# A change to a kernel

A Trainium2 kernel in raw Bass. Each change is traced through the code before it is run; then its result is given, and at the end why.

## The inputs

The reference program's inputs, by name, type and shape:

~~~text
x: float32 [16, 100, 256]
ctx_1024: float32 [16, 361, 256]
g_xattn: float32 [2]
g_ffn: float32 [2]
L0_xattn_Wq: float32 [256, 256]
L0_xattn_bq: float32 [256]
L0_xattn_Wk: float32 [256, 256]
L0_xattn_bk: float32 [256]
L0_xattn_Wv: float32 [256, 256]
L0_xattn_bv: float32 [256]
L0_xattn_Wo: float32 [256, 256]
L0_xattn_bo: float32 [256]
L0_ffn_router_w: float32 [8, 256]
L0_ffn_w1: float32 [8, 1024, 256]
L0_ffn_b1: float32 [8, 1024]
L0_ffn_w2: float32 [8, 256, 1024]
L0_ffn_b2: float32 [8, 256]
L1_xattn_Wqkv: float32 [256, 768]
L1_xattn_bqkv: float32 [768]
L1_xattn_Wqkv_aux: float32 [256, 768]
L1_xattn_bqkv_aux: float32 [768]
L1_xattn_Wo: float32 [256, 256]
L1_xattn_bo: float32 [256]
L1_xattn_g: float32 [16]
L1_ffn_sW1: float32 [1, 256, 1024]
L1_ffn_sb1: float32 [1, 1024]
L1_ffn_sW2: float32 [1, 1024, 256]
L1_ffn_sb2: float32 [1, 256]
L1_ffn_rW1: float32 [15, 256, 512]
L1_ffn_rb1: float32 [15, 512]
L1_ffn_rW2: float32 [15, 512, 256]
L1_ffn_rb2: float32 [15, 256]
L1_ffn_gW: float32 [256, 15]
L1_ffn_gb: float32 [15]
~~~

## The kernel

This version passes the check below. Parts that the changes do not touch are left out, as marked.

~~~python
import math
from contextlib import ExitStack
from dataclasses import dataclass
from typing import Callable
import concourse.bass as bass
from concourse import mybir
F32 = mybir.dt.float32
F16 = mybir.dt.float16
BF16 = mybir.dt.bfloat16
I32 = mybir.dt.int32
U32 = mybir.dt.uint32
ACT = mybir.ActivationFunctionType
# ... lines 13 to 15 left out
P = 128
B, T, D = 16, 100, 256
S = 361
H, DH = 16, 16
KC = D // P
# ... lines 21 to 29 left out
def need(eng, sem, value):
    if not isinstance(value, int) or value > 0:
        eng.wait_ge(sem, value)
# ... lines 33 to 89 left out
class Pool:
    def __init__(self, nc, stage, at, spent=()):
        self.nc, self.stage, self.at = nc, stage, at
        self.spent, self.allocated, self.owned = list(spent), [], []
    def sb(self, name, shape, dt=F32):
        tile = self.nc.alloc_sbuf_tensor_at(f"{self.stage}_{name}", shape, dt, offset=self.at)
        self.at += -(-math.prod(shape[1:]) * BYTES[dt] // 32) * 32
        return tile
    def fresh(self, name):
        self.owned.append(self.nc.alloc_semaphore(f"{self.stage}_{name}"))
        return self.owned[-1]
    def sem(self, name):
        self.allocated.append(self.spent.pop(0) if self.spent else self.fresh(name))
        return self.allocated[-1]
# ... lines 104 to 120 left out
class Constants:
    def __init__(self, nc, m, g_xattn, g_ffn):
        self.ident = m.sb("ident", [P, P])
# ... lines 124 to 128 left out
    def build(self, pool):
        pool.memset(self.ident[:, :], 0.0).then_inc(self.zeroed, 1)
        pool.wait_ge(self.zeroed, 1)
        pool.affine_select(out=self.ident[:, :], in_=self.ident[:, :], compare_op=ALU.not_equal, fill=1.0,
# ... lines 133 to 141 left out
def attend0(nc, m, consts, psum, xs, prep, early, x_in, ctxT, Wq, bq, Wk, bk, Wv, bv, Wo, bo):
    ident, mhalf, tanhg = consts.ident, consts.mhalf, consts.tanhs[:, 0:1]
    GB, NG = 4, B // 4
# ... lines 145 to 197 left out
    def sync(sp):
# ... lines 199 to 205 left out
        def load_x(bs, loaded):
            at = slice(bs[0], bs[-1] + 1)
            sp.dma_start(xs[:, at, :], x_in[at].rearrange("b t d -> t b d")).then_inc(loaded, 16)
# ... lines 209 to 228 left out
    def gpsimd(pool):
# ... lines 230 to 253 left out
        def bias_x(b):
            pool.wait_ge(xhat_ready, b + 1)
            pool.wait_ge(scaled, 1)
            pool.tensor_tensor(xs[:, b, :], xs[:, b, :], bob[0:T, :], ALU.add).then_inc(x_biased, 1)
# ... lines 258 to 280 left out
    def vector(dve):
        measured = [0]
        def moments(bs):
            for b in bs:
                last = dve.bn_stats(stats[:, b, :], xs[:, b, :])
# ... lines 286 to 306 left out
        def normed(b):
            dve.wait_ge(newton_step, 4 * (GROUP_OF[b] + 1))
            need(dve, ready["xT"], b - 1)
            dve.tensor_scalar(xhat[b % 2][:, :], xs[:, b, :], mv[:, b, 0:1], rstd[:, b:b + 1],
# ... lines 311 to 339 left out
        def residual(t):
            dve.wait_ge(ready["out"], t + 1)
            dve.wait_ge(x_biased, t + 1)
            dve.scalar_tensor_tensor(out=xs[:, t, :], in0=ring_bank("out", t)[0:T, 0:D], scalar=tanhg[0:T, 0:1],
                                     in1=xs[:, t, :], op0=ALU.mult, op1=ALU.add).then_inc(x_ready, 1)
        dve.memset(vn[:, :, :, :], 0.0).then_inc(vn_zeroed, 1)
        dve.wait_ge(consts.built, 2)
        strips = ident[:, :].rearrange("p (r x) -> p r x", x=2 * DH)
        dve.tensor_reduce(own[:, 0:1], strips[:, :, 0:DH], XY, ALU.add)
        dve.tensor_reduce(own[:, 1:2], strips[:, :, DH:2 * DH], XY, ALU.add).then_inc(masks_set, 1)
        dve.tensor_copy(identb[:, :], ident[:, :]).then_inc(masks_set, 1)
# ... lines 351 to 369 left out
        dve.tensor_scalar(bob[:, :], bob[:, :], tanhg[:, 0:1], None, ALU.mult).then_inc(scaled, 1)
# ... lines 371 to 408 left out
    def scalar(act):
        def take_xT(b):
            act.wait_ge(ready["xT"], b + 1)
            need(act, ready["query"], b - 1)
            act.activation(xT[b % 2][:, :, :], ring_bank("xT", b)[:, 0:KC * T].rearrange("p (c t) -> p c t", c=KC), ACT.Copy).then_inc(taken["xT"], 1)
# ... lines 414 to 418 left out
        def take_q(b):
# ... lines 420 to 422 left out
            for i in range(KC):
                for a in range(2):
                    last = act.activation(qz[b % 2][:, i, a, :], ring_bank("query", b)[:, i * T:(i + 1) * T], ACT.Identity,
                                          bias=bqm[:, i, a:a + 1], scale=own[:, a:a + 1])
# ... lines 427 to 438 left out
        def take_o(t):
            act.wait_ge(ready["sum"], t + 1)
            need(act, ready["out"], t)
            act.activation(oT[:, :], ring_bank("sum", t)[:, 0:KC * T], ACT.Copy).then_inc(taken["sum"], 1)
# ... lines 443 to 475 left out
    def tensor(pe):
# ... lines 477 to 482 left out
        def transposes(b):
            bank = into("xT", b)
            pe.wait_ge(xhat_ready, b + 1)
            for c in range(KC):
                last = pe.transpose(bank[:, c * T:(c + 1) * T], xhat[b % 2][:, c * P:(c + 1) * P], ident[0:T, 0:T])
# ... lines 488 to 611 left out
        for name, at in ring[-2:]:
# ... lines 613 to 615 left out
class Early:
# ... lines 617 to 663 left out
    def scalar(self, act):
        act.wait_ge(self.rest_loaded, 16 * 7)
        act.activation(self.gexp[:, :], self.gexp[:, :], ACT.Exp, scale=-1.0).then_inc(self.gexp_ready, 1)
# ... lines 667 to 671 left out
    def vector(self, dve):
        own, rowsum, ident = self.own, self.rowsum, self.consts.ident
        strips = ident[:, :].rearrange("p (r x) -> p r x", x=32)
# ... lines 675 to 678 left out
        dve.tensor_reduce(self.lane[:, :], ident[:, :].rearrange("p (r m h) -> p h r m", m=8, h=4)[:, :, :, 0:2], XY, ALU.add).then_inc(self.masks_set, 1)
# ... lines 680 to 704 left out
def attend1(nc, m, consts, psum, xs, prep, early, fed, first, second):
    ident, mhalf, tanhg = consts.ident, consts.mhalf, consts.tanhs[:, 1:2]
    GB, NG = 4, B // 4
# ... lines 708 to 769 left out
    def gpsimd(pool):
# ... lines 771 to 774 left out
        def bias_x(b):
            pool.wait_ge(xhat_ready, b + 1)
            pool.wait_ge(bo_scaled, 1)
            pool.tensor_tensor(xs[:, b, :], xs[:, b, :], bob[0:T, :], ALU.add).then_inc(x_biased, 1)
# ... lines 779 to 805 left out
    def vector(dve):
        def moments(g):
            if g < 2:
                fed.summed(dve, g)
            for b in range(g * GB, (g + 1) * GB):
                last = dve.bn_stats(stats[:, b, :], xs[:, b, :])
# ... lines 812 to 830 left out
        def normed(b):
            dve.wait_ge(newton_step, 4 * (b // GB + 1))
            need(dve, ready["xT"], b - 1)
            dve.tensor_scalar(xhat[b % 2][:, :], xs[:, b, :], mv[:, b, 0:1], rstd[:, b:b + 1],
# ... lines 835 to 882 left out
        def residual(b):
            dve.wait_ge(ready["out"], b + 1)
            dve.wait_ge(x_biased, b + 1)
            dve.scalar_tensor_tensor(out=xs[:, b, :], in0=ring_bank("out", b)[0:T, 0:D], scalar=tanhg[0:T, 0:1],
                                     in1=xs[:, b, :], op0=ALU.mult, op1=ALU.add).then_inc(x_ready, 1)
# ... lines 888 to 946 left out
    def scalar(act):
# ... lines 948 to 952 left out
        def take_xT(b):
            act.wait_ge(ready["xT"], b + 1)
            need(act, ready["value_own"], b - NX + 1)
            act.activation(xT[b % NX][:, :, :], ring_bank("xT", b)[:, 0:KC * T].rearrange("p (c t) -> p c t", c=KC),
                           ACT.Copy).then_inc(taken["xT"], 1)
        def take_own(b):
# ... lines 959 to 962 left out
            for i in range(KC):
                for a in range(2):
                    act.activation(qz[b % NK][:, i, a, :], bank[:, i * T:(i + 1) * T], ACT.Identity, bias=bqm[:, i, a:a + 1], scale=own[:, a:a + 1])
# ... lines 966 to 980 left out
        def take_sum(b, i):
# ... lines 982 to 984 left out
            act.activation(osb[i][b % 2][:, :], ring_bank(name, b)[:, 0:HG * T], ACT.Copy).then_inc(taken[name], 1)
        def take_mixT(b):
            act.wait_ge(ready["mixT"], b + 1)
            need(act, ready["out"], b)
            act.activation(mixT[:, :, :], ring_bank("mixT", b)[:, 0:KC * T].rearrange("p (c t) -> p c t", c=KC), ACT.Copy).then_inc(taken["mixT"], 1)
# ... lines 990 to 1031 left out
    def tensor(pe):
# ... lines 1033 to 1044 left out
        def turn_max(b):
            bank = into("max", b)
            pe.wait_ge(max_done, (b + 1) * UNITS * HALVES)
            pe.transpose(bank[:, 0:T], negmax[b % 2][:, :], ident[0:T, 0:T]).then_inc(ready["max"], 1)
# ... lines 1049 to 1056 left out
        def turn_x(b):
            bank = into("xT", b)
            pe.wait_ge(xhat_ready, b + 1)
            for c in range(KC):
                last = pe.transpose(bank[:, c * T:(c + 1) * T], xhat[b % 2][:, c * P:(c + 1) * P], ident[0:T, 0:T])
# ... lines 1062 to 1125 left out
        def turn_sums(b, i):
# ... lines 1127 to 1129 left out
            for g_ in range(HG):
                last = pe.transpose(bank[0:T, g_ * P:(g_ + 1) * P], osb[i][b % 2][:, g_ * T:(g_ + 1) * T], ident[:, :])
# ... lines 1132 to 1151 left out
        def turn_mix(b):
            bank = into("mixT", b)
            pe.wait_ge(mix_ready, b + 1)
            for c in range(KC):
                last = pe.transpose(bank[:, c * T:(c + 1) * T], mix[:, c * P:(c + 1) * P], ident[0:T, 0:T])
# ... lines 1157 to 1225 left out
        for name, at in ring[-2:]:
# ... lines 1227 to 1231 left out
        self.eng, self.sem, self.n = eng, sem, 0
# ... lines 1233 to 1253 left out
    turn: Callable
    take_turn: Callable
    logits: Callable
    take_logits: Callable
    scale_bias: Callable
    scale_normed: Callable
    add_normed: Callable
    turn_taken: object
    logits_taken: object
    early_tensor: Callable = None
    early_scalar: Callable = None
def experts(nc, m, consts, psum, xs, name, x_out, router, router_b, pack1, pack2, b2, top, ff, shared):
    ident, mhalf, tanhg = consts.ident, consts.mhalf, consts.tanhs[:, 3:4] if shared else consts.tanhs[:, 2:3]
    N, GATHERS, SCATTERS = 3, 6, 4
    E = router.shape[1]
    TOK = B * T
    TILES = (TOK * top + E * (P - 1)) // P
    ALL = -(-TOK // P)
    NT = TILES
    FC = ff // P
    UNIT = 4
    U = FC // UNIT
    B1 = KC * ff
    GB, NG = 4, B // 4
    CB = top * B
    PAD_ROW = TOK * top
    BIG = -3.0e38
    xhat = m.sb("xhat", [T, B, D])
    xhd = nc.dram_tensor(f"{name}_normed", (TOK, D), F32).ap()
    ways = nc.dram_tensor(f"{name}_results", (PAD_ROW + TILES * P, D), F32).ap()
    stats, mv = m.sb("stats", [T, B, 6]), m.sb("mv", [T, B, 2])
    var, r0, newt, rstd = (m.sb(n, [T, B]) for n in ("var", "r0", "newt", "rstd"))
    rw, rb = m.sb("router", [P, KC, E]), m.sb("router_b", [P, E])
    tri, ones = m.sb("tri", [T, T]), m.sb("ones", [T, P])
    cols = m.sb("cols", [P, P])
    steps_of_p = m.sb("steps_of_p", [P, ALL])
    rev = m.sb("rev", [P, E])
    before = m.sb("before", [P, E, E])
    tok = m.sb("tok", [T, B])
    pad_row = m.sb("pad_row", [P, TILES])
    sel, key = m.sb("sel", [T, B, E]), m.sb("key", [T, B, E])
    w_loaded, consts_set, half_set, b2_loaded = (m.sem(n) for n in ("w_loaded", "consts_set", "half_set", "b2_loaded"))
    stats_ready, root_ready, newton_step = m.sem("stats_ready"), m.sem("root_ready"), m.sem("newton_step")
    xhat_ready, xhat_saved = m.sem("xhat_ready"), m.sem("xhat_saved")
    if shared:
        sw1_in, sb1_in, sw2_in, sb2_in = shared
        FS = sw1_in.shape[1] // P
        GT = GB * T
        sw = m.sb("sw", [P, KC * FS * P + FS * D])
        sw1 = sw[:, 0:KC * FS * P].rearrange("p (c f) -> p c f", c=KC)
# ... lines 1304 to 1309 stand in the diff
    else:
        xTr = [m.sb(f"xTr{i}", [P, KC, 2 * T]) for i in range(2)]
        b2all = m.sb("b2", [P, E, D])[:, :, :]
    turned, turn_taken, logits_ready, logits_taken = (m.sem(n) for n in ("turned", "turn_taken", "logits_ready", "logits_taken"))
    norm_steps = [0]
    def turned_in(i):
        return sxT[:, :, i * 2 * T:(i + 1) * 2 * T] if shared else xTr[i % 2][:, :, :]
    def norm_then(dve, instruction):
        instruction.then_inc(newton_step, 1)
        norm_steps[0] += 1
        dve.wait_ge(newton_step, norm_steps[0])
    def load(sp):
        sp.dma_start(rw[:, :, :], router.rearrange("(c p) e -> p c e", p=P)).then_inc(w_loaded, 16)
        if router_b is not None:
            sp.dma_start(rb[:, :], router_b.partition_broadcast(P)).then_inc(w_loaded, 16)
        if shared:
            sp.dma_start(sw1[:, :, :], sw1_in.rearrange("(c p) f -> p c f", p=P)).then_inc(sw_loaded, 16)
            with nc.allow_non_contiguous_dma("one bias a partition"):
                sp.dma_start(sb1[:, :], sb1_in.rearrange("(c p) -> p c", p=P)).then_inc(sw_loaded, 16)
            sp.dma_start(sw2[:, :, :], sw2_in.rearrange("(c p) d -> p c d", p=P)).then_inc(sw_loaded, 16)
            sp.dma_start(sb2[:, :], sb2_in.partition_broadcast(P)).then_inc(sw_loaded, 16)
        else:
            sp.dma_start(b2all, b2.partition_broadcast(P)).then_inc(b2_loaded, 16)
    def fill(pool):
        iota = pool.iota
        imprecise = dict(allow_small_or_imprecise_dtypes=True)
        pool.memset(ones[:, :], 1.0).then_inc(half_set, 1)
        pool.memset(before[:, :, :], 1.0).then_inc(half_set, 1)
        iota(cols[:, :], pattern=[[1, P]], base=0, channel_multiplier=0, **imprecise).then_inc(consts_set, 1)
        iota(steps_of_p[:, :], pattern=[[P, ALL]], base=0, channel_multiplier=0, **imprecise).then_inc(consts_set, 1)
        iota(rev[:, :], pattern=[[-1, E]], base=E, channel_multiplier=0, **imprecise).then_inc(consts_set, 1)
        iota(tok[:, :], pattern=[[T, B]], base=0, channel_multiplier=1, **imprecise).then_inc(consts_set, 1)
        iota(pad_row[:, :], pattern=[[P, TILES]], base=PAD_ROW + TOK, channel_multiplier=1, **imprecise).then_inc(consts_set, 1)
        pool.wait_ge(half_set, 2)
        pool.affine_select(out=tri[:, :], in_=ones[:, 0:T], compare_op=ALU.is_gt, fill=0.0, base=0,
                           pattern=[[1, T]], channel_multiplier=-1).then_inc(consts_set, 1)
        pool.affine_select(out=before[:, :, :], in_=before[:, :, :], compare_op=ALU.is_gt, fill=0.0, base=0,
                           pattern=[[1, E], [-1, E]], channel_multiplier=0).then_inc(consts_set, 1)
    def moments(dve, p):
        at = of_pair(p)
        for b in (2 * p, 2 * p + 1):
            last = dve.bn_stats(stats[:, b, :], xs[:, b, :])
        norm_then(dve, last)
        for b in (2 * p, 2 * p + 1):
            last = dve.bn_aggr(mv[:, b, :], stats[:, b, :])
        norm_then(dve, last)
        dve.tensor_scalar(var[:, at], mv[:, at, 1], EPS, None, ALU.add).then_inc(stats_ready, 1)
    def root(pool, p):
        at = of_pair(p)
        pool.wait_ge(stats_ready, p + 1)
        pool.tensor_tensor(r0[:, at], var[:, at], mhalf[0:T, :].to_broadcast([T, 2]), ALU.pow).then_inc(root_ready, 1)
    def normed(dve, p):
        at = of_pair(p)
# ... lines 1363 to 1365 left out
        norm_then(dve, dve.tensor_tensor(newt[:, at], newt[:, at], var[:, at], ALU.mult))
        norm_then(dve, dve.tensor_scalar(newt[:, at], newt[:, at], -0.5, 1.5, ALU.mult, ALU.add))
        norm_then(dve, dve.tensor_tensor(rstd[:, at], r0[:, at], newt[:, at], ALU.mult))
        for b in (2 * p, 2 * p + 1):
            dve.tensor_scalar(xhat[:, b, :], xs[:, b, :], mv[:, b, 0:1], rstd[:, b:b + 1],
                              ALU.subtract, ALU.mult).then_inc(xhat_ready, 1)
    def keep(sp, p):
        sp.wait_ge(xhat_ready, 2 * p + 2)
        sp.dma_start(xhd[2 * p * T:(2 * p + 2) * T].rearrange("(b t) d -> t b d", t=T), xhat[:, of_pair(p), :]).then_inc(xhat_saved, 16)
    def turn(pe, p, j, banks):
        pe.wait_ge(xhat_ready, 2 * p + 2)
        for c in range(KC):
            last = pe.transpose(banks[:, c, SPARE:SPARE + T], xhat[:, 2 * p + j, c * P:(c + 1) * P], ident[0:T, 0:T])
        last.then_inc(turned, 1)
    def take_turn(act, p, j, banks):
        act.wait_ge(turned, 2 * p + j + 1)
        if not shared:
            need(act, logits_ready, p - 1)
        act.activation(turned_in(p)[:, :, j * T:(j + 1) * T], banks[:, 0:KC, SPARE:SPARE + T], ACT.Copy).then_inc(turn_taken, 1)
    def logits(pe, p, bank):
        pe.wait_ge(w_loaded, 16 if router_b is None else 32)
        pe.wait_ge(turn_taken, 2 * p + 2)
        for j in range(2):
            for c in range(KC):
                last = pe.matmul(bank[0:T, SPARE + j * E:SPARE + (j + 1) * E], turned_in(p)[:, c, j * T:(j + 1) * T], rw[:, c, :],
                                 start=(c == 0), stop=(c == KC - 1))
        last.then_inc(logits_ready, 1)
    def take_logits(act, p, bank):
        act.wait_ge(logits_ready, p + 1)
        raw = sel if router_b is None else key
        act.activation(raw[:, of_pair(p), :], bank[0:T, SPARE:SPARE + 2 * E].rearrange("p (b e) -> p b e", e=E), ACT.Copy).then_inc(logits_taken, 1)
    def scale_bias(act):
        act.wait_ge(sw_loaded, 64)
        act.activation(sb2[:, :], sb2[:, :], ACT.Copy, scale=tanhg[:, 0:1]).then_inc(sb2_ready, 1)
    def scale_normed(act, p):
        act.wait_ge(xhat_ready, 2 * p + 2)
        need(act, base_step, 2 * (p - 1))
        act.activation(scaled_normed[p % 2][:, :, :], xhat[:, of_pair(p), :], ACT.Copy, scale=tanhg[0:T, 0:1]).then_inc(sx_ready, 1)
    def add_normed(pool, p):
        pool.wait_ge(sx_ready, p + 1)
        pool.tensor_tensor(xs[:, of_pair(p), :], xs[:, of_pair(p), :], scaled_normed[p % 2][:, :, :], ALU.add).then_inc(base_step, 1)
        pool.wait_ge(base_step, 2 * p + 1)
        pool.wait_ge(sb2_ready, 1)
        pool.tensor_tensor(xs[:, of_pair(p), :], xs[:, of_pair(p), :], sb2[0:T, :].unsqueeze(1).to_broadcast([T, 2, D]), ALU.add).then_inc(base_step, 1)
    prep = Prepared(load, fill, root, moments, normed, keep, turn, take_turn, logits, take_logits, scale_bias, scale_normed, add_normed,
                    turn_taken, logits_taken)
    def main(m, early=None):
        gates = m.sb("gates", [T, top, B])
        if shared:
# ... lines 1415 to 1420 stand in the diff
            parts = [m.sb(f"ways{i}", [T, GB, D])[:, :, :] for i in range(NG)]
            parts += [xhat[:, g * GB:(g + 1) * GB, :] for g in range(NG)]
        mask = m.sb("mask", [T, B, E])
        rowmax = m.sb("rowmax", [T, B])
        value = m.sb("value", [T, top, B])
        pick = m.sb("pick", [T, top, B, E])
        norm_sum, norm_rec = m.sb("norm_sum", [T, B]), m.sb("norm_rec", [T, B])
        picked = m.sb("picked", [T, top, B, E])
        rank, first = m.sb("rank", [T, CB]), m.sb("first", [T, CB])
        above = m.sb("above", [T, CB, ALL])
        tile_of, lane_of = m.sb("tile_of", [T, CB]), m.sb("lane_of", [T, CB])
        full = m.sb("full", [T, E, ALL])
        tiles_of, start, end = (m.sb(n, [T, E]) for n in ("tiles_of", "start", "end"))
        below = m.sb("below", [T, E, E])
        ranks = m.sb("ranks", [T, B, E])
        running = [m.sb(f"running{i}", [T, B, E]) for i in range(2)]
        in_tile = m.sb("in_tile", [T, CB, TILES], F16)
        tile_vals = m.sb("tile_vals", [T, CB, 2, TILES], F16)
        lane_at = m.at
        in_lane = m.sb("in_lane", [T, CB, P], F16)
        passed = m.sb("passed", [1, TILES, E])
        expert_f = m.sb("expert_f", [1, TILES])
        expert_of = m.sb("expert_of", [1, NT], I32)
        row_f, empty = m.sb("row_f", [P, TILES]), m.sb("empty", [P, TILES])
        from_row, to_row = m.sb("from_row", [P, NT], U32), m.sb("to_row", [P, NT], U32)
        def slots(what, shape, dt=F32):
            return [m.sb(f"{what}{i}", shape, dt) for i in range(N)]
        xT, hT = slots("xT", [P, KC, P]), slots("hT", [P, FC, P])
        xt = [m.sb(f"xt{i}", [P, D]) for i in range(GATHERS)]
        yt = [m.sb(f"yt{i}", [P, D]) for i in range(SCATTERS)]
        w1, w2 = slots("w1_", [P, B1 + FC]), slots("w2_", [P, FC * D])
        if shared:
            spare = Pool(nc, "ex1", lane_at)
            parts = [spare.sb(f"ways{i}", [T, GB, D])[:, :, :] for i in range(2)]
            parts += [xhat[:, g * GB:(g + 1) * GB, :] for g in range(NG)]
            parts += [w[0:T, 0:GB * D].rearrange("p (b d) -> p b d", d=D) for w in w1 + w2]
        PARTS_N = len(parts)
        ps_h, ps_y, ps_t = psum[:, 0:N, :], psum[:, N:2 * N, :], psum[:, 2 * N:2 * N + 2, :]
        route_step, exp_in, exp_out = m.sem("route_step"), m.sem("exp_in"), m.sem("exp_out")
        mask_ready, ranks_ready, onehots_ready, table_ready = (m.sem(n) for n in ("mask_ready", "ranks_ready", "onehots_ready", "table_ready"))
        expert_ready, rows_ready = m.sem("expert_ready"), m.sem("rows_ready")
        w1_in, w2_in = [m.sem(f"w1_in{i}") for i in range(N)], [m.sem(f"w2_in{i}") for i in range(N)]
        gathered = [m.fresh(f"gathered{i}") for i in range(GATHERS)]
        scattered = [m.fresh(f"scattered{i}") for i in range(SCATTERS)]
        xT_ready, xT_taken, h_ready, h_taken = (m.sem(n) for n in ("xT_ready", "xT_taken", "h_ready", "h_taken"))
        y_ready, y_taken = m.sem("y_ready"), m.sem("y_taken")
# ... lines 1467 to 1473 stand in the diff
        def shared_gelu(act, g, fs):
            for f in fs:
                act.wait_ge(sh_ready, g * FS + f + 1)
                if f == 0:
                    need(act, sy_ready, (g - 1) * GB)
                act.activation(shT[g % 2][:, f, :], ps_h[:, f % 2, 0:GT], ACT.Gelu, bias=sb1[:, f:f + 1]).then_inc(sh_taken, 1)
        def shared_hidden(pe, g, fs):
            pe.wait_ge(sw_loaded, 64)
            pe.wait_ge(turn_taken, (g + 1) * GB)
            for f in fs:
                need(pe, sh_taken, g * FS + f - 1)
                for c in range(KC):
                    last = pe.matmul(ps_h[:, f % 2, 0:GT], sw1[:, c, f * P:(f + 1) * P], sxT[:, c, g * GT:(g + 1) * GT],
                                     start=(c == 0), stop=(c == KC - 1))
                last.then_inc(sh_ready, 1)
        def ways_loaded(sp):
            for s in range(SCATTERS):
                sp.wait_ge(scattered[s], 16 * len(range(s, NT, SCATTERS)))
            for i in range(NG * top):
                g, way = i // top, i % top
                row = way * TOK + g * GB * T
                sp.dma_start(parts[i][:, :, :],
                             ways[row:row + GB * T].rearrange("(b t) d -> t b d", t=T)).then_inc(ways_in[i], 16)
        def add_last(pool, g):
            for i in range(g * top, (g + 1) * top):
                b = g * GB + GB - 1
                pool.wait_ge(weighted, i + 1)
                need(pool, last_added, i if i % top else 0)
                pool.tensor_tensor(xs[:, b, :], xs[:, b, :], weighted_row[i % 2][:, :], ALU.add).then_inc(last_added, 1)
        def add_ways(dve, g):
            for i in range(g * top, (g + 1) * top):
                way = i % top
                dve.wait_ge(ways_in[i], 16)
                need(dve, added, i * (GB - 1) if way else 0)
                for j in range(GB - 1):
                    b = g * GB + j
                    dve.scalar_tensor_tensor(out=xs[:, b, :], in0=parts[i][:, j, :], scalar=gates[:, way, b:b + 1], in1=xs[:, b, :],
                                             op0=ALU.mult, op1=ALU.add).then_inc(added, 1)
        def weight_last(act, g):
            for i in range(g * top, (g + 1) * top):
                b = g * GB + GB - 1
                act.wait_ge(ways_in[i], 16)
                need(act, last_added, i - 1)
                act.activation(weighted_row[i % 2][:, :], parts[i][:, GB - 1, :], ACT.Copy,
                               scale=gates[:, i % top, b:b + 1]).then_inc(weighted, 1)
        def summed(eng, g):
            eng.wait_ge(added, (g + 1) * top * (GB - 1))
            eng.wait_ge(last_added, (g + 1) * top)
        def finished(eng):
# ... lines 1523 to 1529 stand in the diff
        done = 0
        for use in CLOSING:
            for b in ((use[1],) if use[0] == "shared" else range(use[1] * GB, (use[1] + 1) * GB)):
                done += 1
                closed[b] = done
        def close(dve):
            count, last_of = 0, [0] * B
            for use in CLOSING:
                if use[0] == "shared":
# ... lines 1539 to 1546 stand in the diff
                    dve.sem_inc(sy_taken, 1)
                else:
                    g, way = use[1:]
                    i = g * top + way
                    dve.wait_ge(ways_in[i], 16)
                    need(dve, added, max(last_of[g * GB:(g + 1) * GB]))
                    for j in range(GB):
                        b = g * GB + j
                        dve.scalar_tensor_tensor(out=xs[:, b, :], in0=parts[i][:, j, :], scalar=gates[:, way, b:b + 1], in1=xs[:, b, :],
                                                 op0=ALU.mult, op1=ALU.add).then_inc(added, 1)
                        count += 1
                        last_of[b] = count
        def store(sp, bs):
            at = slice(bs[0], bs[-1] + 1)
            sp.wait_ge(added, max(closed[at]))
            sp.dma_start(x_out[at].rearrange("b t d -> t b d"), xs[:, at, :]).then_inc(x_stored, 16)
        def sync(sp):
            def expert(t):
                return sp.value_load(expert_of[0:1, t:t + 1], min_val=0, max_val=pack1.shape[0] - 1)
            def load_in(t):
                need(sp, h_ready, (t - N + 1) * U)
                need(sp, h_taken, (t - N + 1) * U)
                sp.dma_start(w1[t % N][:, :], pack1[bass.ds(expert(t), 1)].rearrange("o p n -> p (o n)")).then_inc(w1_in[t % N], 16)
            def load_out(t):
                need(sp, y_ready, t - N + 1)
                sp.dma_start(w2[t % N][:, :], pack2[bass.ds(expert(t), 1)].rearrange("o p n -> p (o n)")).then_inc(w2_in[t % N], 16)
            sp.wait_ge(expert_ready, 1)
            for t in range(-3, NT):
                if live(t + 3):
                    load_in(t + 3)
                if live(t + 2):
                    load_out(t + 2)
                if shared and t == -1:
                    sp.dma_start(b2s, b2.partition_broadcast(P)).then_inc(b2_loaded, 16)
            if shared:
                ways_loaded(sp)
                stores = [range(g * GB, (g + 1) * GB) for g in range(NG - 1)] + [range(B - GB, B - 1), range(B - 1, B)]
                for bs in stores:
                    store(sp, bs)
                sp.wait_ge(x_stored, 16 * len(stores))
        def gpsimd(pool):
            def gather(t):
                need(pool, xT_ready, t - GATHERS + 1)
                pool.indirect_dma_start(xt[t % GATHERS][:, :], None, xhd,
                                        bass.IndirectOffsetOnAxis(from_row[:, t:t + 1], 0)).then_inc(gathered[t % GATHERS], 16)
            def scatter(t):
                pool.wait_ge(y_taken, t + 1)
                pool.indirect_dma_start(ways, bass.IndirectOffsetOnAxis(to_row[:, t:t + 1], 0),
                                        yt[t % SCATTERS][:, :], None).then_inc(scattered[t % SCATTERS], 16)
            def add_shared(n):
                pool.wait_ge(sy_taken, n + 1)
                pool.tensor_tensor(xs[:, n, :], xs[:, n, :], addend[:, n % GB, :], ALU.add).then_inc(base_step, 1)
            if shared:
                pool.wait_ge(base_step, B)
# ... lines 1601 to 1604 left out
            for t in range(-GATHERS, NT + 1):
                if shared and t == 0:
# ... lines 1607 to 1612 left out
        def vector(dve):
# ... lines 1614 to 1617 left out
            def route():
# ... lines 1619 to 1649 left out
                then(dve.tensor_scalar(gates[:, :, :], value[:, :, :], tanhg[0:T, 0:1], None, ALU.mult))
# ... lines 1651 to 1687 left out
                                       cols[0:T, 0:TILES].unsqueeze(1).to_broadcast([T, CB, TILES]), ALU.is_equal))
                for k in range(top):
                    of_k = slice(k * B, (k + 1) * B)
                    dve.tensor_tensor(tile_vals[:, of_k, 0, :], in_tile[:, of_k, :],
                                      tok[:, :].unsqueeze(2).to_broadcast([T, B, TILES]), ALU.mult)
                    then(dve.tensor_scalar(tile_vals[:, of_k, 1, :], in_tile[:, of_k, :], float(k + 1), None, ALU.mult))
                    dve.tensor_tensor(in_lane[:, of_k, :], lane_of[:, of_k].unsqueeze(2).to_broadcast([T, B, P]),
                                      cols[0:T, :].unsqueeze(1).to_broadcast([T, B, P]), ALU.is_equal).then_inc(onehots_ready, 1)
                dve.wait_ge(table_ready, 1)
                token, choice = ps_y[:, 0, 0:TILES], ps_y[:, 0, TILES:2 * TILES]
                then(dve.tensor_scalar(empty[:, :], choice, 0.0, None, ALU.is_equal))
                then(dve.tensor_tensor(empty[:, :], empty[:, :], pad_row[:, :], ALU.mult))
                then(dve.tensor_scalar(row_f[:, :], choice, float(TOK), -float(TOK), ALU.mult, ALU.add))
                then(dve.tensor_tensor(row_f[:, :], row_f[:, :], token, ALU.add))
                then(dve.tensor_copy(from_row[:, 0:NT], token))
                then(dve.tensor_tensor(to_row[:, 0:NT], row_f[:, :], empty[:, :], ALU.add))
                dve.sem_inc(rows_ready, 1)
            def take_xT(t):
                dve.wait_ge(xT_ready, t + 1)
                need(dve, h_ready, (t - N + 1) * U)
                dve.tensor_copy(xT[t % N][:, :, :], ps_t[:, 0, 0:D].rearrange("p (c t) -> p c t", c=KC)).then_inc(xT_taken, 1)
            def take_y(t):
                e = dve.value_load(expert_of[0:1, t:t + 1], min_val=0, max_val=E - 1)
                dve.wait_ge(y_ready, t + 1)
                need(dve, scattered[t % SCATTERS], t // SCATTERS * 16)
                dve.tensor_tensor(yt[t % SCATTERS][:, :], ps_y[:, t % N, 0:D], b2s[:, bass.ds(e, 1), :].rearrange("p o d -> p (o d)"),
                                  ALU.add).then_inc(y_taken, 1)
            route()
            dve.wait_ge(expert_ready, 1)
            for t in range(-1, NT + 1):
                if early is not None and t == 3:
                    early.vector(dve)
                if live(t + 1):
                    take_xT(t + 1)
                if t == 1:
                    dve.wait_ge(b2_loaded, 16)
                if live(t - 1):
                    take_y(t - 1)
            if shared:
                dve.wait_ge(base_step, B + 2 * GB)
                close(dve)
        def scalar(act):
            def hidden_gelu(t):
                for u in range(U):
                    act.wait_ge(h_ready, t * U + u + 1)
                    if u == 0:
                        need(act, y_ready, t - N + 1)
                    for i in range(UNIT):
                        c = u * UNIT + i
# ... lines 1737 to 1747 stand in the diff
                early.scalar(act)
            else:
                act.activation(sel[:, :, :], key[:, :, :], ACT.Exp).then_inc(exp_out, 1)
# ... lines 1751 to 1762 stand in the diff
                pe.wait_ge(gathered[t % GATHERS], (t // GATHERS + 1) * 16)
                need(pe, xT_taken, t)
                for c in range(KC):
                    last = pe.transpose(ps_t[:, 0, c * P:(c + 1) * P], xt[t % GATHERS][:, c * P:(c + 1) * P], ident[:, :])
                last.then_inc(xT_ready, 1)
            def hidden(t):
                pe.wait_ge(w1_in[t % N], (t // N + 1) * 16)
                pe.wait_ge(xT_taken, t + 1)
                for u in range(U):
                    need(pe, h_taken, t * U + u - N + 1)
                    for i in range(UNIT):
                        f = (u * UNIT + i) * P
                        for c in range(KC):
                            last = pe.matmul(ps_h[:, (t * U + u) % N, i * P:(i + 1) * P], w1[t % N][:, c * ff + f:c * ff + f + P],
                                             xT[t % N][:, c, :], start=(c == 0), stop=(c == KC - 1))
                    last.then_inc(h_ready, 1)
            def result(t):
                pe.wait_ge(h_taken, (t + 1) * U)
                need(pe, y_taken, t - N + 1)
                pe.wait_ge(w2_in[t % N], (t // N + 1) * 16)
                for c in range(FC):
                    last = pe.matmul(ps_y[:, t % N, 0:D], hT[t % N][:, c, :], w2[t % N][:, c * D:(c + 1) * D], start=(c == 0), stop=(c == FC - 1))
                last.then_inc(y_ready, 1)
            def rank():
                pe.wait_ge(consts_set, 7)
                pe.wait_ge(mask_ready, 1)
# ... lines 1789 to 1794 stand in the diff
                    need(pe, sy_taken, n - 1)
                    for c in range(FS):
                        last = pe.matmul(shared_bank(n), shT[g % 2][:, c, n % GB * T:(n % GB + 1) * T], sw2[:, c, :],
                                         start=(c == 0), stop=(c == FS - 1))
                    last.then_inc(sy_ready, 1)
            def table():
                for k in range(top):
                    pe.wait_ge(onehots_ready, k + 1)
                    for b in range(B):
                        c = k * B + b
                        last = pe.matmul(ps_y[:, 0, 0:2 * TILES], in_lane[:, c, :], tile_vals[:, c, :, :].rearrange("p v t -> p (v t)"),
                                         start=(c == 0), stop=(c == CB - 1))
                last.then_inc(table_ready, 1)
            if shared:
                shared_hidden(pe, 0, range(FS // 2, FS))
                shared_hidden(pe, 1, range(FS // 2))
            rank()
            if early is not None:
# ... lines 1813 to 1838 stand in the diff
            prep.early_scalar = lambda act: shared_gelu(act, 0, range(FS // 2))
        fed = Fed(ways_loaded, add_last, add_ways, weight_last, summed, finished, drained)
        return Programs(sync, gpsimd, vector, scalar, tensor), fed
    return prep, main
def build(nc, a, out):
    with ExitStack() as ctx:
        base = nc.sbuf_base
        arena = ctx.enter_context(nc.sbuf_tensor("arena", [P, (nc.sbuf_usable_end - base) // 4 - 16], F32))
        psum = ctx.enter_context(nc.psum_tensor("kept_psum", [P, 8, 512], F32))
        kept = Pool(nc, "kept", -(-base // 32) * 32)
        consts = Constants(nc, kept, a["g_xattn"], a["g_ffn"])
        xs = kept.sb("x", [T, B, D])
        top = Pool(nc, "at1", nc.sbuf_usable_end // 32 * 32 - EARLY_BYTES)
        early = Early(nc, top, consts, psum, a["ctxT"], *(a[f"L1_xattn_{n}"] for n in ("Wqkv", "bqkv", "Wqkv_aux", "bqkv_aux", "Wo", "bo", "g")))
        p0 = Pool(nc, "ex0", kept.at)
        prep0, main0 = experts(nc, p0, consts, psum, xs, "ex0", None, a["router0"], None, a["pack0_in"], a["pack0_out"], a["L0_ffn_b2"],
                               2, 1024, None)
        m0 = Pool(nc, "at0", p0.at)
        first0 = attend0(nc, m0, consts, psum, xs, prep0, early, a["x"], a["ctxT"],
                                     *(a[f"L0_xattn_{n}"] for n in ("Wq", "bq", "Wk", "bk", "Wv", "bv", "Wo", "bo")))
        e0 = Pool(nc, "ex0", p0.at)
        second0, fed = main0(e0, early)
        after0 = Handover(kept, "first", m0.allocated)
        after1 = Handover(kept, "second", p0.allocated + e0.allocated)
        p1 = Pool(nc, "ex1", kept.at, p0.allocated + e0.allocated)
        prep1, main1 = experts(nc, p1, consts, psum, xs, "ex1", out, a["L1_ffn_gW"], a["L1_ffn_gb"], a["pack1_in"], a["pack1_out"], a["L1_ffn_rb2"],
                               3, 512, [a[f"L1_ffn_{n}"] for n in ("sW1", "sb1", "sW2", "sb2")])
        m1 = Pool(nc, "at1", p1.at, m0.allocated)
        first1 = attend1(nc, m1, consts, psum, xs, prep1, early, fed, after0, after1)
        e1 = Pool(nc, "ex1", p1.at, p1.spent + m1.spent)
        second1, _ = main1(e1)
        leave = Programs(after0.leave, after0.clear, after0.leave, after0.leave, after0.leave)
        run(nc, first0, leave, second0, first1, second1)
        nc.clear_and_free_semaphores([sem for m in (kept, top, p0, m0, e0, p1, m1, e1) for sem in m.owned])
        nc.all_engine_barrier()
def packed(np, w1, w2, b1):
    e, _, f = w1.shape
    return (np.concatenate([w1.reshape(e, KC, P, f).transpose(0, 2, 1, 3).reshape(e, P, KC * f),
                            b1.reshape(e, f // P, P).transpose(0, 2, 1)], axis=2),
            w2.reshape(e, f // P, P, D).transpose(0, 2, 1, 3).reshape(e, P, f // P * D))
def by_strip(w):
    lead = w.shape[:-1]
    n = len(lead)
    return w.reshape(*lead, 4, KC, 2, DH).transpose(*range(n), n + 1, n, n + 2, n + 3).reshape(*lead, D)
def kernel(**inputs):
    import numpy as np
    import concourse.bacc as bacc
    from concourse.bass_utils import run_bass_kernel_spmd as run
    a = {k: np.asarray(v) for k, v in inputs.items()}
    laid = {k: v for k, v in a.items() if k.startswith(("x", "g_", "L0_xattn", "L1_xattn"))}
# ... lines 1889 to 1908 left out
~~~

## The check

Each version is built for the chip and then run in the instruction-level simulator with its race detector on. The run must end, and the outputs must be finite and agree with the reference within bounds. A version can fail by a data race, a semaphore race, a deadlock, NaN or inf, wrong values, a read of memory that it has not written, or a refusal by the build. The simulator fills memory that was never written with NaN and refuses most reads of bytes that still belong to an earlier tile.

## Change 1, to the kernel above

~~~diff
--- before.py
+++ after.py
@@ -1304,6 +1304,7 @@
         sw2 = sw[:, KC * FS * P:].rearrange("p (c d) -> p c d", d=D)
         sb1, sb2 = m.sb("sb1", [P, FS]), m.sb("sb2", [P, D])
         sxT = m.sb("sxT", [P, KC, TOK])
+        scaled_at = m.at
         scaled_normed = [m.sb(f"scaled_normed{i}", [T, 2, D]) for i in range(2)]
         sw_loaded, sh_ready, sh_taken, sy_ready, sy_taken, sx_ready, base_step, sb2_ready = (
             m.sem(n) for n in ("sw_loaded", "sh_ready", "sh_taken", "sy_ready", "sy_taken", "sx_ready", "base_step", "sb2_ready"))
@@ -1415,6 +1416,7 @@
             shT = [m.sb(f"shT{i}", [P, FS, GT]) for i in range(2)]
             addend = m.sb("addend", [T, GB, D])
             b2s = m.sb("b2", [P, E, D])[:, :, :]
+            syT = Pool(nc, "ex1", scaled_at).sb("syT", [P, KC, GT])
         else:
             b2s = b2all
             weighted_row = [m.sb(f"weighted{i}", [T, D]) for i in range(2)]
@@ -1467,7 +1469,13 @@
         ways_in = [m.sem(f"ways_in{i}") for i in range(PARTS_N)]
         added, x_stored = m.sem("added"), m.sem("x_stored")
         weighted, last_added = m.sem("weighted"), m.sem("last_added")
+        syT_ready, syT_taken = m.sem("syT_ready"), m.sem("syT_taken")
+        LONG = 3 if shared else 0
+        def long_bank(c):
+            return (ps_h[:, 2, 0:GT], ps_t[:, 1, 0:GT])[c]
         def shared_bank(n):
+            if n < LONG * GB:
+                return (ps_t[0:T, 0, 0:D], ps_t[0:T, 1, 0:D], ps_h[0:T, 2, 0:D], ps_t[0:T, 0, 0:D])[n % GB]
             return (ps_h[0:T, 2, 0:D], ps_t[0:T, 1, 0:D])[n % 2]
         def live(t):
             return 0 <= t < NT
@@ -1523,7 +1531,7 @@
             summed(eng, NG - 1)
         def drained(pe):
             pe.wait_ge(y_taken, NT)
-        CLOSING = ([("shared", n) for n in range(2 * GB, 2 * GB + 3)] + [("way", 0, 0), ("way", 0, 1), ("shared", 3 * GB - 1), ("way", 0, 2)]
+        CLOSING = ([("way", 0, 0), ("way", 0, 1)] + [("shared", n) for n in range(2 * GB, 3 * GB)] + [("way", 0, 2)]
                    + [("way", g, k) for g in (1, 2) for k in range(top)] + [("way", 3, 0), ("shared", 3 * GB), ("way", 3, 1), ("way", 3, 2)]
                    + [("shared", n) for n in range(3 * GB + 1, B)])
         closed = [0] * B
@@ -1539,8 +1547,11 @@
                     n = use[1]
                     dve.wait_ge(sy_ready, n + 1)
                     need(dve, added, last_of[n])
-                    dve.scalar_tensor_tensor(out=xs[:, n, :], in0=shared_bank(n), scalar=tanhg[0:T, 0:1], in1=xs[:, n, :],
-                                             op0=ALU.mult, op1=ALU.add).then_inc(added, 1)
+                    if n < LONG * GB:
+                        dve.tensor_tensor(xs[:, n, :], shared_bank(n), xs[:, n, :], ALU.add).then_inc(added, 1)
+                    else:
+                        dve.scalar_tensor_tensor(out=xs[:, n, :], in0=shared_bank(n), scalar=tanhg[0:T, 0:1], in1=xs[:, n, :],
+                                                 op0=ALU.mult, op1=ALU.add).then_inc(added, 1)
                     count += 1
                     last_of[n] = count
                     dve.wait_ge(added, count)
@@ -1737,11 +1748,17 @@
                         last = act.activation(hT[t % N][:, c, :], ps_h[:, (t * U + u) % N, i * P:(i + 1) * P], ACT.Gelu,
                                               bias=w1[t % N][:, B1 + c:B1 + c + 1])
                     last.then_inc(h_taken, 1)
+            def shared_turn(g):
+                act.wait_ge(syT_ready, g + 1)
+                act.wait_ge(base_step, B)
+                need(act, sy_ready, g * GB)
+                for c in range(KC):
+                    act.activation(syT[:, c, :], long_bank(c), ACT.Copy, scale=tanhg[:, 0:1]).then_inc(syT_taken, 1)
             def shared_take(g):
                 for n in range(g * GB, (g + 1) * GB):
                     act.wait_ge(sy_ready, n + 1)
                     need(act, base_step, B + n - GB + 1 if n >= GB else 0)
-                    act.activation(addend[:, n % GB, :], shared_bank(n), ACT.Copy, scale=tanhg[0:T, 0:1]).then_inc(sy_taken, 1)
+                    act.activation(addend[:, n % GB, :], shared_bank(n), ACT.Copy).then_inc(sy_taken, 1)
             act.wait_ge(exp_in, 1)
             if router_b is None:
                 act.activation(norm_rec[:, :], norm_sum[:, :], ACT.Exp).then_inc(exp_out, 1)
@@ -1751,12 +1768,18 @@
             if shared:
                 shared_gelu(act, 0, range(FS // 2, FS))
                 shared_gelu(act, 1, range(FS))
+                shared_turn(0)
+                shared_gelu(act, 2, range(2))
                 shared_take(0)
-                shared_gelu(act, 2, range(FS))
+                shared_gelu(act, 2, range(2, FS - 2))
+                shared_turn(1)
+                shared_gelu(act, 2, range(FS - 2, FS - 1))
                 shared_take(1)
+                shared_gelu(act, 2, range(FS - 1, FS))
             for t in range(NT):
                 hidden_gelu(t)
             if shared:
+                shared_turn(2)
                 shared_gelu(act, 3, range(FS))
         def tensor(pe):
             def turn(t):
@@ -1789,6 +1812,22 @@
                 by_lane = mask[:, :, :].rearrange("p b e -> p (b e)")
                 pe.matmul(ps_y[0:T, 1, 0:B * E], tri[:, :], by_lane, start=True, stop=True)
                 pe.matmul(ps_y[0:T, 2, 0:B * E], ones[:, 0:T], by_lane, start=True, stop=True).then_inc(ranks_ready, 1)
+            def shared_long(g):
+                pe.wait_ge(sh_taken, (g + 1) * FS)
+                need(pe, sy_taken, g * GB)
+                need(pe, syT_taken, g * KC)
+                for c in range(KC):
+                    for f in range(FS):
+                        last = pe.matmul(long_bank(c), sw2[:, f, c * P:(c + 1) * P], shT[g % 2][:, f, :], start=(f == 0), stop=(f == FS - 1))
+                last.then_inc(syT_ready, 1)
+            def shared_turned(g):
+                pe.wait_ge(syT_taken, (g + 1) * KC)
+                for n in range(g * GB, (g + 1) * GB):
+                    if n % GB == GB - 1:
+                        pe.wait_ge(sy_taken, g * GB + 1)
+                    for c in range(KC):
+                        last = pe.transpose(shared_bank(n)[:, c * P:(c + 1) * P], syT[:, c, n % GB * T:(n % GB + 1) * T], ident[:, :])
+                    last.then_inc(sy_ready, 1)
             def shared_result(g):
                 pe.wait_ge(sh_taken, (g + 1) * FS)
                 for n in range(g * GB, (g + 1) * GB):
@@ -1813,26 +1852,32 @@
                 early.tensor(pe)
             if shared:
                 shared_hidden(pe, 1, range(FS // 2, FS))
-                shared_result(0)
-                shared_hidden(pe, 2, range(FS))
+                shared_long(0)
+                shared_hidden(pe, 2, range(2))
+                shared_turned(0)
+                shared_hidden(pe, 2, range(2, FS - 2))
             table()
             if early is not None:
                 early.tensor_done(pe)
             if shared:
-                shared_result(1)
+                shared_long(1)
+                shared_hidden(pe, 2, range(FS - 2, FS - 1))
+                shared_turned(1)
+                shared_hidden(pe, 2, range(FS - 1, FS))
                 pe.wait_ge(sh_taken, 3 * FS)
+                pe.wait_ge(sy_taken, 2 * GB)
             for t in range(-1, NT + 1):
                 if live(t + 1):
                     turn(t + 1)
-                if shared and t == 2:
-                    pe.wait_ge(sy_taken, 2 * GB)
                 if live(t):
                     hidden(t)
                 if live(t - 1):
                     result(t - 1)
             if shared:
-                shared_result(2)
-                shared_hidden(pe, 3, range(FS))
+                shared_long(2)
+                shared_hidden(pe, 3, range(2))
+                shared_turned(2)
+                shared_hidden(pe, 3, range(2, FS))
                 shared_result(3)
         if shared:
             prep.early_tensor = lambda pe: shared_hidden(pe, 0, range(FS // 2))
~~~

### Trace

1. The hunks in order:
   - `scaled_at = m.at` records the address of `scaled_normed`.
   - `syT` [P, KC, GT] is placed at that address.
   - Semaphores `syT_ready` and `syT_taken` are added. `LONG` is 3 for the shared block. `long_bank(c)` is ps_h bank 2 or ps_t bank 1. `shared_bank` has a new four-entry map for n < 12.
   - `CLOSING` is reordered.
   - `close` uses a plain add for n < 12.
   - The scalar engine gains `shared_turn`, and `shared_take` loses its scale.
   - The scalar order interleaves turns, takes and pieces of `shared_gelu(2, ...)`.
   - The tensor engine gains `shared_long` and `shared_turned`.
   - The tensor order is interleaved, and a wait on `sy_taken` moves ahead of the expert loop.

2. `syT` bytes. `scaled_normed` is two tiles of 2*256*4 = 2048 bytes, so 4096 bytes. `syT` takes 2*400*4 = 3200 bytes, which fits over them with no growth. Could the write in `shared_turn` hit `scaled_normed` while it is still read? Each `add_normed(p)` adds 2 to `base_step`, and eight pairs give 16. `act.wait_ge(base_step, B)` waits for 16, so the reads are finished. That closes it.

3. Semaphores. Both layers take two more names through `m.sem`. In the first layer they are fresh and go unused. They enter `e0.allocated`, so they are handed over and cleared with the others. The full count of live semaphores cannot be formed from the printed lines.

4. `shared_long` shapes and banks. Stationary `sw2[:, f, c * P:(c + 1) * P]` is [128, 128], moving `shT[g % 2][:, f, :]` is [128, 400], and the output is [128, 400] fp32, or 1600 bytes, inside one 2 KiB bank. With N = 3, `long_bank` gives banks 2 and 7. Each c opens its own group with start at f = 0 in its own bank, so the rule in the Trainium skill's PSUM page about two open groups in one bank is kept. The banks could hold old spare-column data, but `rank()` has waited for `mask_ready`, which follows the routing that consumes the logits. Legal.

5. `shared_turned` shapes. Input `syT[:, c, ...]` is [128, 100], the identity is [128, 128], and the output [100, 128] goes to a slice of [100, 256]. The four n of a group use banks 6, 7, 2, 6. The fourth reuses bank 6, which still holds n = 0, and so it has
   `if n % GB == GB - 1: pe.wait_ge(sy_taken, g * GB + 1)`.
   For g = 0 this requires `sy_taken >= 1` before the transposes of n = 3.

6. Who raises `sy_taken` to 1? The increments are in `shared_take` on the scalar engine and in `close` on the vector engine. `close` runs only after all expert tiles and after `dve.wait_ge(base_step, B + 2 * GB)`, far later. So the first is `shared_take(0)` at n = 0, which itself needs only `sy_ready >= 1`.

7. What stands before `shared_take(0)` in the scalar queue? The new order is
   `shared_gelu(act, 1, range(FS))`, `shared_turn(0)`, `shared_gelu(act, 2, range(2))`, `shared_take(0)`.
   The unchanged body of `shared_gelu` holds
   `if f == 0: need(act, sy_ready, (g - 1) * GB)`.
   For g = 2 and f = 0 that is `sy_ready >= 4`. No hunk touches this function: the hunk at 1467 ends with `def live(t)`, before it. Does `sy_ready` reach 4 without `shared_take(0)`?

8. Running the tensor queue by hand:
   - `shared_long(0)` waits for `sh_taken >= FS`, supplied by the gelus of group 0, and sets `syT_ready` to 1.
   - `shared_hidden(pe, 2, range(2))` needs `sh_taken` of 2*FS - 1 and then 2*FS, supplied by the gelus of group 1, and raises `sh_ready` to 2*FS + 2.
   - `shared_turned(0)` waits for `syT_taken >= 2`, supplied by `shared_turn(0)`, which sits before the blocked place in the scalar queue.
   - n = 0 sets `sy_ready` to 1, n = 1 to 2, n = 2 to 3.
   - n = 3 waits for `sy_taken >= 1`.

9. Running the scalar queue by hand:
   - The gelus of groups 0 and 1 pass. For g = 1 the need is 0, so no wait is issued.
   - `shared_turn(0)` passes with `syT_ready` at 1 and `base_step` at 16, and `syT_taken` becomes 2.
   - `shared_gelu(2, f = 0)`: `sh_ready >= 2*FS + 1` holds, then `sy_ready >= 4` is tested while the value is 3.
   - It stays blocked, so `shared_take(0)` is never reached and `sy_taken` stays 0.

10. Could another instruction break this circle? `sy_ready` is raised only in `shared_turned` and `shared_result`. `shared_result(3)` is the only remaining call of the latter, at the end of the same tensor queue. `sy_taken` has no earlier source (step 6). Each engine runs its own stream in order, and a wait holds what follows it in that stream. The tensor engine holds at `sy_taken` 0 < 1 and the scalar engine at `sy_ready` 3 < 4, each needing the other's later instruction. The value of FS does not matter.

    In the earlier code `shared_result(0)` stood before `shared_hidden(2)`, and the scalar order had `shared_take(0)` before any gelu of group 2. The gelu wait was then satisfiable. Placing `range(2)` ahead of the take makes it a cycle.

11. The remaining places. `close` uses `dve.tensor_tensor` with one PSUM input and one SBUF input, which is within the PSUM page's limit of one PSUM tensor input. `shared_take` without a scale matches the scale already applied in `shared_turn`, where `tanhg[:, 0:1]` covers 128 partitions as `scale_bias` already uses it. `CLOSING` lists n = 8..11 consecutively, so group 2's fourth transpose can meet `sy_taken >= 9` once n = 8 is closed. None of this is reached.

12. Could something fail before the hang? The operands in steps 4 and 5 are legal. Bank 6 at n = 0 is written after `syT_taken`, and after `mask_ready` through `rank()`. The unprinted end of the attention ring decides the older readers of that bank and cannot be judged here. The certain fault is the cycle of steps 8 to 10, met on every schedule. The forecast is a deadlock in the second layer: the fourth transpose waits for the first take, and that take waits behind a gelu that needs the fourth transpose.

Verdict before the run: it deadlocks (chance of passing: 3 in 100).

### Result

The version deadlocked.

~~~text
DeadlockException: Deadlock detected!
simulate(): machine quiescent with 29 timeline(s) still parked — deadlock:
  core 0 I-10176: parked on SemWait { wait: SyncWait { sync_type: semaphore, id: 129, ant_name: Some("ex0_logits_taken"), wait_mode: sem_ge_imm, wait_value: Some(4), wait_reg: None }, receive_overhead_ns: 8 }
  core 0 I-1512: parked on SemWait { wait: SyncWait { sync_type: semaphore, id: 213, ant_name: Some("ex0_ways_in4"), wait_mode: sem_ge_imm, wait_value: Some(1), wait_reg: None }, receive_overhead_ns: 0 }
  core 0 I-17422: parked on SemWait { wait: SyncWait { sync_type: semaphore, id: 178, ant_name: Some("ex0_route_step"), wait_mode: sem_ge_imm, wait_value: Some(1), wait_reg: None }, receive_overhead_ns: 29 }
[cut]
~~~

## Trying a fix

Steps 8 to 10 hold. By pool order, reused `ex0_logits_taken` (4) is likely `sy_ready`, and `ex0_route_step` (1) `sy_taken`; the message is cut. Group 2's gelu overwrites `shT[0]`, whose only earlier reader is now `shared_long(0)`. Its wait should count `syT_ready`, at g - 1.

~~~diff
--- before.py
+++ after.py
@@ -1484,5 +1484,5 @@
                 act.wait_ge(sh_ready, g * FS + f + 1)
                 if f == 0:
-                    need(act, sy_ready, (g - 1) * GB)
+                    need(act, syT_ready, g - 1)
                 act.activation(shT[g % 2][:, f, :], ps_h[:, f % 2, 0:GT], ACT.Gelu, bias=sb1[:, f:f + 1]).then_inc(sh_taken, 1)
         def shared_hidden(pe, g, fs):
~~~

Group 2 now waits for `syT_ready` 1 and group 3 for 2, raised by the last matmuls of `shared_long(0)` and `shared_long(1)`, the last readers of each `shT` slot. The scalar queue then reaches `shared_take(0)`, which frees the fourth transpose. No tile or semaphore is added. The remaining risk lies behind the old fault: older readers of banks 2, 6 and 7, and the left-out order of `add_shared`. The printed waits look sufficient. Chance of passing: 88 in 100.

The patched version passed the check.

The run confirms that the order is satisfiable and the values pass in the simulator; the patched version was not run on a chip. The patch cures the fault and gives up no part of the change. It was tested only with all hunks together. The forecast's "the last readers of each `shT` slot" is false: `shared_long(2)` and `shared_result(3)` read the slots later. The two named calls are the last readers before each overwrite.

## Why change 1 failed

A wait must not stand ahead, in its own queue, of work that its signal needs; the rule comes from the code. Before the change, `shared_take(0)` preceded every gelu of group 2, and `shared_result(0)` both read `shT[0]` and raised `sy_ready`, so the wait protected the slot and could be met. A chip would hang too (not run): the Trainium skill names an unsatisfiable set of semaphore waits as a cause of hangs.

The trace in hindsight. Steps 7 to 10 decided it, and they hold. Step 3 left the semaphore count open; the run shows that the kernel was built and simulated. Step 12's doubt about older readers of bank 6 rested on left-out lines; the patched version, which keeps that bank use, settles it for the simulator only. The trace did not work out the recycled names, which would have told it how a message would name the pair. The printed lines fix them: `sy_ready` is the thirteenth name that `p1` takes, and `ex0_logits_taken` is the thirteenth in `p0.allocated`; `sy_taken` is the fourteenth, and `ex0_route_step` is the first in `e0.allocated`. The waits for 4 and for 1 in the message are therefore those of steps 8 and 9. It named no second fault, and the passing run shows none.

To carry over. When a buffer's last reader moves to a new stage and the queues are interleaved, check every old wait that guarded the buffer: its signal must come no earlier than the end of the new reader's last read, and must not depend on work later in the waiting queue.
